# A change to a kernel

A Trainium2 kernel in Tile. Each change is traced through the code before it is run; then its result is given, and at the end why.

## The inputs

From the reference program:

~~~python
kernel_name = 'mk_adaln_ffn_d2_seqx_r8_5d5998'
~~~

The reference program's inputs, by name, type and shape:

~~~text
x: float32 [64, 32, 512]
itok_B_8_3872: int32 [64]
itok_B_2_6: int32 [64]
L0_cond_log_dt: float32 [32]
L0_cond_C: float32 [32, 64, 2]
L0_cond_log_A_real: float32 [32, 64]
L0_cond_A_imag: float32 [32, 64]
L0_cond_D: float32 [32]
L0_ffn_weight: float32 [512, 512]
L0_ffn_lora_A: float32 [8, 512, 16]
L0_ffn_lora_B: float32 [8, 16, 512]
L0_ffn_gw1: float32 [32, 512]
L0_ffn_gb1: float32 [32]
L0_ffn_ln_gamma: float32 [32]
L0_ffn_ln_beta: float32 [32]
L0_ffn_gw2: float32 [8, 32]
L0_ffn_gb2: float32 [8]
L1_cond_W_gate: float32 [1376, 512]
L1_cond_W_up: float32 [1376, 512]
L1_cond_W_down: float32 [512, 1376]
L1_cond_A_gate: float32 [1, 16, 16, 512]
L1_cond_B_gate: float32 [1, 16, 1376, 16]
L1_cond_A_up: float32 [1, 16, 16, 512]
L1_cond_B_up: float32 [1, 16, 1376, 16]
L1_cond_A_down: float32 [1, 16, 16, 1376]
L1_cond_B_down: float32 [1, 16, 512, 16]
L1_ffn_gate_w: float32 [16, 512]
L1_ffn_w_gate_up: float32 [16, 256, 512]
L1_ffn_w_down: float32 [16, 512, 128]
L1_ffn_shared_w_gate_up: float32 [1024, 512]
L1_ffn_shared_w_down: float32 [512, 512]
~~~

## The kernel

This version passes the check below. Parts that the changes do not touch are left out, as marked.

~~~python
from contextlib import ExitStack
import numpy as np
import concourse.bass as bass
import concourse.tile as tile
from concourse import mybir
from concourse._compat import with_exitstack
F32 = mybir.dt.float32
I32 = mybir.dt.int32
AF = mybir.ActivationFunctionType
ALU = mybir.AluOpType
AX = mybir.AxisListType
PSUM = bass.MemoryType.PSUM
DRAM = bass.MemoryType.DRAM
P = 128
B, H, L = 64, 32, 512
NS = 64
TB, NTB = 512, 4
HB = TB // B
NC = L // P
NT = B * H // P
E0, R0, G0 = 8, 16, 32
CAP = int(3.0 * B * H / E0)
F, NF = 1376, 11
E1 = 16
QC = P // 4
NS1 = 4
NTE = 47
NTU = 42
NA, NB = 16, 32
NQ = NA + NB
KW = 640
SLOT = 1536
GB = 8
NG, TG = B // GB, GB * H
HG = GB // 2
RK = 16
TW = HG * RK // 2
DW = L // 2 + 2 * TW
FP = NF * P
BW = L // 2
NJ = (NF + 1) // 2
NQ_A = NC + NJ
AW = 2 * RK * NQ_A
TWO_PI_HI = 6.28125
TWO_PI_LO = 2.0 * np.pi - 6.28125
LN2_HI = 0.693145751953125
LN2_LO = np.log(2.0) - 0.693145751953125
MAGIC = 12582912.0
EDGE = 3.1415925
C_ID, C_ONE, C_POS, C_L, C_R = 0, 128, 256, 304, 308
C_SGN, C_B1, C_B2, C_IOTA = 310, 311, 315, 319
C_OWN = 335
C_HALF = 339
NCONST = 355
D_UP, D_COL, D_TOK = 0, 128, 256
NDISP = 272
# ... lines 57 to 70 left out
    for at, phase in ((C_B1, p < NS), (C_B2, p >= NS)):
# ... lines 72 to 85 left out
def kernel_body(ctx: ExitStack, tc: tile.TileContext, a: dict, out: bass.AP):
    nc = tc.nc
    mm, tt, ts = nc.tensor.matmul, nc.vector.tensor_tensor, nc.vector.tensor_scalar
    stt, red = nc.vector.scalar_tensor_tensor, nc.vector.tensor_reduce
    const = ctx.enter_context(tc.tile_pool(name="const", bufs=1))
    keep = ctx.enter_context(tc.tile_pool(name="keep", bufs=1, side="right"))
    dram = ctx.enter_context(tc.tile_pool(name="dram", bufs=1, space=DRAM))
    ps_mm = ctx.enter_context(tc.tile_pool(name="ps_mm", bufs=2, space=PSUM))
    ps_td = ctx.enter_context(tc.tile_pool(name="ps_td", bufs=2, space=PSUM))
    ps_acc = ctx.enter_context(tc.tile_pool(name="ps_acc", bufs=4, space=PSUM))
    def bank(pool, name):
        return pool.tile([P, TB], F32, tag="bank", name=name)
    def over(x, n):
        return x.unsqueeze(2).to_broadcast([x.shape[0], x.shape[1], n])
    def rows(x, n):
        return x.unsqueeze(1).to_broadcast([x.shape[0], n, x.shape[1]])
    first = ExitStack()
    wl0 = first.enter_context(tc.tile_pool(name="wl0", bufs=1))
    cst = const.tile([P, NCONST], F32, name="cst")
    s4 = wl0.tile([P, 5, H], F32, name="s4")
    nc.sync.dma_start(s4, a["s4"])
    nc.sync.dma_start(cst, a["cst"])
    dsk = wl0.tile([1, H], F32, name="dsk")
    nc.gpsimd.dma_start(dsk, a["dskip"])
    ints = wl0.tile([P, 2, B], I32, name="ints")
    nc.gpsimd.dma_start(ints[:, 0, :], a["length"].partition_broadcast(P))
    nc.gpsimd.dma_start(ints[:, 1, :], a["lora_idx"].partition_broadcast(P))
    row0 = wl0.tile([P, 3 * G0 + E0], F32, name="row0")
    nc.gpsimd.dma_start(row0, a["row0"].partition_broadcast(P))
    gw2 = wl0.tile([G0, E0], F32, name="gw2")
    nc.gpsimd.dma_start(gw2, a["gw2"])
    ag = wl0.tile([P, NC, G0 + P], F32, name="ag")
    nc.gpsimd.dma_start(ag, a["ag"])
    gw = const.tile([P, NC, QC], F32, name="gw")
    nc.gpsimd.dma_start(gw, a["gw"])
    ident = cst[:, C_ID : C_ID + P]
    ones = cst[:, C_ONE : C_ONE + P]
    def col(i):
        return cst[:, i : i + 1]
    def top2(v, oh, best, low, pool):
        t, n = v.shape[1], v.shape[2]
        iota = rows(cst[:, C_IOTA : C_IOTA + n], t)
        at = pool.tile([P, t], F32, tag="top_at", name="top_at")
        cand = pool.tile([P, t, n], F32, tag="top_cand", name="top_cand")
        rest = pool.tile([P, t, n], F32, tag="top_rest", name="top_rest")
# ... lines 131 to 140 left out
    xall = keep.tile([P, NC, H, B], F32, name="xall")
# ... lines 142 to 144 left out
    w0 = wl0.tile([P, NC + 1, L], F32, name="w0")
    nc.sync.dma_start(w0, a["w0"])
    kpad = dram.tile([H, KW], F32, name="kpad")
    intf = wl0.tile([P, 2, B], F32, name="intf")
    mlen = wl0.tile([P, NC, B], F32, name="mlen")
# ... lines 150 to 153 left out
    wcond = cond.enter_context(tc.tile_pool(name="wcond", bufs=1, side="right"))
    lora = cond.enter_context(tc.tile_pool(name="lora", bufs=2, side="right"))
    stream = cond.enter_context(tc.tile_pool(name="stream", bufs=4, side="right"))
    sums_d = dram.tile([NF, P, 4 * BW], F32, name="sums_d")
    shared_d = dram.tile([P, 3 * BW], F32, name="shared_d")
    blocks = {}
    def fetch(n):
        g, j = divmod(n, NF)
        blocks[n] = stream.tile([P, 7 * BW], F32, tag="w", name=f"w_{n}")
        if g == 0:
            nc.sync.dma_start(blocks[n][:, 0 : 4 * BW], a["cw"][j])
        else:
            nc.sync.dma_start(blocks[n][:, 0 : 3 * BW], a["cw"][j][:, 0 : 3 * BW])
            nc.sync.dma_start(blocks[n][:, 3 * BW :], sums_d[j])
    def block(n, i):
        return blocks[n][:, i * BW : (i + 1) * BW]
    def combine(n):
        a11, a12, a22, a21, s2, s3, s4 = (block(n, i) for i in range(7))
        tt(s3, a11, a21, ALU.subtract)
        tt(a21, a21, a22, ALU.add)
        tt(s2, a21, a11, ALU.subtract)
        tt(s4, a12, s2, ALU.subtract)
        (nc.gpsimd if n < 2 else nc.sync).dma_start(sums_d[n], blocks[n][:, 3 * BW :])
    wn = wcond.tile([P, NF, 2, DW], F32, name="wn")
    room = [
        [lora.tile([P, 2 * FP], F32, tag="wb", name="kgen"), 2 * FP],
        [lora.tile([P, 2, NC, P], F32, tag="wr", name="kgen_more", bufs=1).rearrange("p k c t -> p (k c t)"), NC * 2 * P],
    ]
    def small(n=H):
        part = next(r for r in room if r[1] >= n)
        part[1] -= n
        return part[0][:, part[1] : part[1] + n]
    def by_head(n, k):
        return small(n * k).rearrange("p (n k) -> p n k", k=k)
    zero = small(P - 1)[:H]
    nc.gpsimd.memset(zero, 0.0)
    nc.gpsimd.dma_start(kpad[:, 0 : P - 1], zero)
    def run(*streams):
        while streams:
            streams = [x for x in streams if next(x, run) is not run]
    def exp_parts(x, n):
# ... lines 195 to 205 left out
        return m, s.bitcast(F32)
    def sine(o, theta, k, at):
        if at is None:
            yield ts(k, theta, 1.0 / (2 * np.pi), MAGIC, ALU.mult, ALU.add)
            yield ts(k, k, MAGIC, None, ALU.subtract)
        else:
            yield ts(k, theta, 1.0 / (2 * np.pi), col(at + 1), ALU.mult, ALU.add)
            yield ts(k, k, MAGIC, MAGIC, ALU.add, ALU.subtract)
        yield stt(o, k, -TWO_PI_HI, theta, ALU.mult, ALU.add)
        yield stt(o, k, -TWO_PI_LO, o, ALU.mult, ALU.add)
        if at is None:
            yield ts(o, o, -EDGE, EDGE, ALU.max, ALU.min)
            nc.scalar.activation(o, o, AF.Sin)
        else:
            yield ts(o, o, col(at + 2), col(at + 3), ALU.max, ALU.min)
            nc.scalar.activation(o, o, AF.Sin, bias=col(at))
    a_im, c_both = s4[:, 2, :], s4[:, 3:5, :]
    start = small(1)
# ... lines 224 to 226 left out
    def exponential(o, x):
        m, s = yield from exp_parts(x, H)
        yield stt(o, m, 1.0, s, ALU.add, ALU.mult)
    run(exponential(dt, s4[:, 0, :]), exponential(a_re, s4[:, 1, :]))
    im, nre = small(), small()
    tt(im, a_im, dt, ALU.mult)
    stt(nre, a_re, -1.0, dt, ALU.mult, ALU.mult)
    pos = cst[:, C_POS : C_POS + NQ]
    dec, th, kk, sn1 = (by_head(HB, NQ) for _ in range(4))
    kk2, sn2 = by_head(HB, NA), by_head(HB, NA)
    th3, k3, sn3 = (by_head(2, H) for _ in range(3))
    ksb = by_head(HB, NB)
    p_re, q_im = small(), small()
    class Kernels:
        def __init__(self, q):
            self.q, self.hs = q, slice(q * HB, (q + 1) * HB)
        def decays(self):
            tt(dec, over(nre[:, self.hs], NQ), rows(pos, HB), ALU.mult)
            nc.scalar.activation(dec, dec, AF.Exp)
        def angles(self):
            yield tt(th, over(im[:, self.hs], NQ), rows(pos, HB), ALU.mult)
            yield from sine(sn1, th, kk, C_B1)
        def more_angles(self):
            yield from sine(sn2, th[:, :, 0:NA], kk2, C_B2)
        def weighed(self):
            hs, self.wk = self.hs, kk2
            yield tt(sn1[:, :, NA:NQ], sn1[:, :, NA:NQ], dec[:, :, NA:NQ], ALU.mult)
            yield tt(self.wk, sn1[:, :, 0:NA], over(p_re[:, hs], NA), ALU.mult)
            yield tt(sn2, sn2, over(q_im[:, hs], NA), ALU.mult)
            yield tt(self.wk, self.wk, sn2, ALU.add)
            yield tt(self.wk, self.wk, dec[:, :, 0:NA], ALU.mult)
        def products(self):
            self.kp = bank(ps_td, f"kp_{self.q}")
            for i in range(HB):
                mm(self.kp[:NA, i * NB : (i + 1) * NB], self.wk[:, i, :], sn1[:, i, NA:NQ], start=True, stop=True)
        def to_memory(self):
            hs = self.hs
            nc.vector.tensor_copy(ksb[:NA], self.kp[:NA, 0 : HB * NB].rearrange("a (h b) -> a h b", b=NB))
            tt(ksb[0:1, :, 0], ksb[0:1, :, 0], dsk[:, hs], ALU.add)
            to = kpad[hs, P - 1 : P - 1 + L].rearrange("h (a b) -> a h b", b=NB)
            nc.scalar.dma_start(to, ksb[:NA])
        def steps(self):
            yield self.decays()
            yield from self.angles()
            yield from self.more_angles()
            yield from self.weighed()
    early = Kernels(0)
    rden, t0, t1 = small(), small(), small()
    def angles():
        yield early.decays()
        yield nc.vector.tensor_copy(th3[:, 0, :], im)
        yield ts(th3[:, 1, :], im, 0.5, None, ALU.mult)
        yield from sine(sn3, th3, k3, None)
        yield from early.angles()
        yield from early.more_angles()
        yield tt(t0, a_re, a_re, ALU.mult)
        yield tt(t1, a_im, a_im, ALU.mult)
        yield tt(t0, t0, t1, ALU.add)
        yield nc.vector.reciprocal(rden, t0)
        yield ts(rden, rden, 2.0, None, ALU.mult)
    def product(out, x, re, im, sign=1):
        yield tt(by_re, x, rows(re, 2), ALU.mult)
        yield tt(by_im, x, rows(im, 2), ALU.mult)
        parts = by_re[:, 0, :], by_im[:, 1, :]
        yield tt(out[0], *parts[::sign], ALU.subtract)
        yield tt(out[1], by_re[:, 1, :], by_im[:, 0, :], ALU.add)
    v, by_re, by_im = (by_head(2, H) for _ in range(3))
    def coefficients():
        m, s = yield from exp_parts(nre, H)
        e1, cm1, n_re, n_im, w0, w1 = (small() for _ in range(6))
        yield tt(e1, m, s, ALU.mult)
# ... lines 298 to 301 left out
        yield tt(n_re, n_re, cm1, ALU.add)
        yield from product((v[:, 0, :], v[:, 1, :]), c_both, n_re, n_im)
        yield from product((w0, w1), v, a_re, a_im, -1)
        yield stt(p_re, w0, col(C_SGN), rden, ALU.mult, ALU.mult)
        yield tt(q_im, w1, rden, ALU.mult)
    run(angles(), coefficients())
    run(early.weighed())
    early.products()
    nc.vector.tensor_copy(intf, ints)
    early.to_memory()
    for _ in range(5):
        mm(bank(ps_mm, "unread"), ident, xT[0][:, 0, :], start=True, stop=True)
    for j in range(NC):
        ts(mlen[:, j, :], intf[:, 0, :], col(C_L + j), None, ALU.is_gt)
    row_a, row_b = const.tile([P, B], I32, name="row_a"), const.tile([P, 3, NG], I32, name="row_b")
    own = wl0.tile([P, 3, NG], I32, name="own")
    rows_f = wl0.tile([P, B + 3 * NG], F32, name="rows_f")
    nc.gpsimd.dma_start(own, a["lora_own"])
    def table_rows():
        ts(rows_f[:, 0:B], intf[:, 1, :], float(P), col(C_L), ALU.mult, ALU.add)
        nc.vector.tensor_copy(row_a, rows_f[:, 0:B])
        nc.vector.tensor_copy(rows_f[:, B:], own.rearrange("p k g -> p (k g)"))
        up, down = rows_f[:, B : B + 2 * NG], rows_f[:, B + 2 * NG :]
        ts(up, up, float(RK), col(C_R), ALU.mult, ALU.add)
        ts(down, down, float(RK), col(C_R + 1), ALU.mult, ALU.add)
        nc.vector.tensor_copy(row_b.rearrange("p k g -> p (k g)"), rows_f[:, B:])
    class Adapters:
        def __init__(self, g):
            self.g, self.step = g, 0
            self.wa = lora.tile([P, GB, AW], F32, tag="wa", name=f"wa_{g}", bufs=1)
            self.wb = lora.tile([P, 2 * FP], F32, tag="wb", name=f"wb_{g}")
            self.wd = lora.tile([P, L], F32, tag="wd", name=f"wd_{g}")
        def rows(self, n):
            g = self.g
            for i in range(self.step, min(self.step + n, GB + 3)):
                if i < GB:
                    at = bass.IndirectOffsetOnAxis(ap=row_a[:, g * GB + i : g * GB + i + 1], axis=0)
                    to, src = self.wa[:, i, :], a["la"]
                else:
                    k = i - GB
                    at = bass.IndirectOffsetOnAxis(ap=row_b[:, k, g : g + 1], axis=0)
                    to, src = self.wd, a["ld"]
                    if k < 2:
                        to, src = self.wb[:, k * FP : (k + 1) * FP], a["lb"]
                nc.vector.memset(to[:, 0:1], 0.0)
                nc.gpsimd.indirect_dma_start(to, None, src, at)
            self.step += n
        def all(self):
            return self.wa.rearrange("p b (i q) -> p b i q", q=NQ_A), self.wb, self.wd
    def columns(g, j):
        lo = j // NJ * RK
        src = got[g][0][:, :, lo : lo + RK, NC + j % NJ].rearrange("p (h s b) r -> p s h b r", h=2, s=2)
        for half in range(2):
            at = half * (TW + L // 2)
            to = wn[:, j, :, at : at + TW].rearrange("p s (b r) -> p s b r", r=RK)
            nc.vector.tensor_copy(to, src[:, :, half])
    def gathered_down(g):
        wr = lora.tile([P, 2, NC, P], F32, tag="wr", name=f"wr_{g}", bufs=1)
        for half in range(2):
            to = wr[:, half].rearrange("p c (k b r) -> p k c b r", k=2, b=HG)
            for k in range(2):
                src = got[g][0][:, half * HG : (half + 1) * HG, k * RK : (k + 1) * RK, 0:NC]
                nc.scalar.copy(to[:, k], src.rearrange("p b r c -> p c b r"))
        return wr
    x1d = dram.tile([NTB, P, NC, TB], F32, name="x1d")
    yd = dram.tile([NTE * P, L], F32, name="yd")
    with tc.tile_pool(name="l0", bufs=1) as l0, tc.tile_pool(name="l0b", bufs=2) as l0b:
        hg = l0.tile([P, NT, G0], F32, name="hg")
        none = l0.tile([P, P], F32, name="none")
        tmp = [l0.tile([P, 4, P], F32, name=f"tmp_{tb}") for tb in range(NTB)]
        mu, var, rstd, nw = (l0.tile([P, NT], F32, name=x) for x in ("mu", "var", "rstd", "nw"))
        gates = l0.tile([P, NT, E0], F32, name="gates_sb")
        oh, best = l0.tile([P, 2, NT, E0], F32, name="oh0"), l0.tile([P, 2, NT], F32, name="best0")
        sg = l0.tile([P, 2, NT], F32, name="sg0")
        cn = bank(ps_acc, "counts")
        def convolved(tb, hl, yT):
            h = tb * HB + hl
            if h % 2 == 0:
                g = l0b.tile([P, 2, L], F32, tag="g", name=f"g_{h}", bufs=3)
                for i, n in ((0, 1), (1, 1)) if h == 0 else ((0, 2),):
                    src = kpad.offset + (h + i) * KW
                    src = bass.AP(tensor=kpad.tensor, offset=src, ap=[[1, P], [KW, n], [1, L]])
                    load = nc.sync.dma_start(g[:, i : i + n, :], src)
                if hl == HB - 2 and tb > 0:
                    with tc.issue_after(load.ins):
                        for n in ((0, 1), (2, 3), ())[tb - 1]:
                            fetch(n)
                        for j in range((tb - 1) * 4, min(tb * 4, NF)):
                            nc.sync.dma_start(wn[:, j, :, TW : TW + L // 2], a["cn"][j])
                if h == HB - 2:
                    with tc.issue_after(load.ins):
                        for later in range(1, NTB):
                            nc.sync.dma_start(xT[later], a["xT"][later])
                toeplitz.append(g)
            g = toeplitz[-1]
            y = bank(ps_mm, f"y_{h}")
            cols = slice(hl * B, (hl + 1) * B)
            for d in range(NC):
                mm(
                    y[:, d * B : NC * B],
                    g[:, h % 2, d * P : (d + 1) * P],
                    xT[tb][:, 0 : NC - d, cols],
                    start=(d == 0),
                    stop=(d == NC - 1),
                )
            tt(yT[:, :, cols], y[:, 0 : NC * B].rearrange("p (c b) -> p c b", b=B), mlen, ALU.mult)
            if tb in (1, 2):
                coming[0].rows(1)
        def by_tokens(tb, yT):
            for i in range(4):
                n = tb * 4 + i
                gt = bank(ps_td, f"gt_{n}")
                for c in range(NC):
                    mm(
                        gt[:, 0 : G0 + P],
                        yT[:, c, i * P : (i + 1) * P],
                        ag[:, c, :],
                        start=(c == 0),
                        stop=(c == NC - 1),
                    )
                tt(hg[:, n, :], gt[:, 0:G0], row0[:, 0:G0], ALU.add)
                nc.scalar.copy(tmp[tb][:, i, :], gt[:, G0 : G0 + P])
        def normed(tb):
            ns = slice(tb * 4, tb * 4 + 4)
            h, m, v, r, w = hg[:, ns, :], mu[:, ns], var[:, ns], rstd[:, ns], nw[:, ns]
            sq = l0b.tile([P, 4, G0], F32, tag="sq", name=f"sq_{tb}", bufs=1)
# ... lines 428 to 443 left out
        def turned(tb):
            tr = bank(ps_td, f"hgT_{tb}")
            for i in range(4):
                nc.tensor.transpose(tr[:G0, i * P : (i + 1) * P], hg[:, tb * 4 + i, :], ident)
            hT = l0b.tile([P, TB], F32, tag="tw", name=f"hT_{tb}")
            nc.scalar.copy(hT[:G0], tr[:G0, :])
            return hT
        def gated(tb, hT):
            gp = bank(ps_td, f"gates_{tb}")
            for i in range(4):
                mm(gp[:, i * E0 : (i + 1) * E0], hT[:G0, i * P : (i + 1) * P], gw2, start=True, stop=True)
            return gp
        def chosen(tb, gp):
            ns = slice(tb * 4, tb * 4 + 4)
            to = gates[:, ns, :]
            tt(to, gp[:, 0 : 4 * E0].rearrange("p (n e) -> p n e", e=E0), rows(row0[:, 3 * G0 :], 4), ALU.add)
            run(top2(to, oh[:, :, ns, :], best[:, :, ns], -1e30, l0))
        def counted(tb):
            for n in range(tb * 4, tb * 4 + 4):
                mm(cn[:, 0 : 2 * E0], ones, oh[:, :, n, :], start=(n == 0), stop=(n == NT - 1))
        def main(yT, ps, o, cs=range(NC)):
            for c in cs:
                mm(
                    ps,
                    w0[:, c, o * P : (o + 1) * P],
                    yT[:, c, :],
                    start=(c == 0),
                    stop=(c == NC - 1),
                )
        def added(tb, o, ps):
            tt(xT[tb][:, o, :], xT[tb][:, o, :], ps, ALU.add)
        toeplitz, coming = [], []
        for tb in range(NTB):
            if tb == 1:
                coming.append(Adapters(0))
                got = [coming[0].all()]
            yT = l0b.tile([P, NC, TB], F32, tag="yT", name=f"yT_{tb}")
            later = Kernels(tb + 1) if tb + 1 < NTB else None
            steps = later.steps() if later is not None else iter(())
            for hl in range(HB):
                convolved(tb, hl, yT)
                next(steps, None)
                next(steps, None)
                if hl == 1 and tb > 0:
                    counted(tb - 1)
                if tb == NTB - 1:
                    for j in range(hl, NF, HB):
                        columns(0, j)
            by_tokens(tb, yT)
            run(steps)
            if tb == 2:
                wr = gathered_down(0)
            ps = [bank(ps_acc, f"main_{tb}_{o}") for o in range(2)]
            main(yT, ps[0], 0)
            if later is not None:
                later.products()
            normed(tb)
            if later is not None:
# ... lines 502 to 514 left out
            if tb == NTB - 1:
                nc.scalar.activation(l0.tile([P, 1], F32, name="one_exp"), col(C_SGN), AF.Exp)
# ... lines 517 to 537 left out
        allowed = l0.tile([P, 2, E0], F32, name="allowed")
# ... lines 539 to 548 left out
        wgt = l0.tile([P, NT * E0], F32, name="wgt")
        tt(wgt, oh[:, 0, :, :].rearrange("p n e -> p (n e)"), oh[:, 1, :, :].rearrange("p n e -> p (n e)"), ALU.add)
        def weighed(tb):
            flat = tmp[tb].rearrange("p i (e r) -> p (i e) r", r=R0)
            tt(flat, flat, over(wgt[:, tb * 4 * E0 : (tb + 1) * 4 * E0], R0), ALU.mult)
        def across(tb):
            tr = bank(ps_td, f"tmpT_{tb}")
            for i in range(4):
                nc.tensor.transpose(tr[:, i * P : (i + 1) * P], tmp[tb][:, i, :], ident)
            tw = l0b.tile([P, TB], F32, tag="tw", name=f"tw_{tb}")
            nc.scalar.copy(tw, tr)
            return tw
        def raised(tb, tw):
            for o in range(NC):
                up = bank(ps_acc, f"lora_{tb}_{o}")
                mm(up, w0[:, NC, o * P : (o + 1) * P], tw, start=True, stop=True)
                added(tb, o, up)
            nc.gpsimd.dma_start(x1d[tb], xT[tb])
# ... lines 567 to 571 left out
        for tb in range(NTB):
# ... lines 573 to 578 left out
    zd = dram.tile([NT * P, L], F32, name="zd")
    wshared = ctx.enter_context(tc.tile_pool(name="wshared", bufs=1))
    sw = [wshared.tile([P, SLOT], F32, name=f"sw_{j}") for j in range(NS1)]
    for j in range(NS1):
        nc.sync.dma_start(sw[j], a["sw"][j])
    glu = ctx.enter_context(tc.tile_pool(name="glu", bufs=2))
    rt = ctx.enter_context(tc.tile_pool(name="rt", bufs=1))
    disp = rt.tile([P, NDISP], F32, name="disp")
    nc.gpsimd.dma_start(disp, a["disp"])
    lg = rt.tile([P, NT, E1], F32, name="lg")
    oh = rt.tile([P, 2, NT, E1], F32, name="oh")
    best, shr = rt.tile([P, 2, NT], F32, name="best"), rt.tile([P, 2, NT], F32, name="shr")
    mx, sm = rt.tile([P, NT], F32, name="mx"), rt.tile([P, NT], F32, name="sm")
    both = rt.tile([P, NT, E1], F32, name="both")
    posi = rt.tile([P, 2, NT], I32, name="posi")
    tok = rt.tile([P, NTE + 1], I32, name="tok")
    of_tile = rt.tile([1, NTE + 1], I32, name="of_tile")
    zT = xT
    NE = NT * E1
    def logits(q):
        lp = bank(ps_td, f"lp_{q}")
        for c in range(NC):
            for n in range(NTB):
                mine = xall[:, c, n * HB : (n + 1) * HB, q * 16 : (q + 1) * 16]
                mm(lp[n * QC : (n + 1) * QC, 0:P], gw[:, c, :], mine, start=(c == 0), stop=(c == NC - 1))
        lt = glu.tile([P, TB], F32, tag="si", name=f"lt_{q}")[:, 0:P]
        nc.scalar.copy(lt, lp[:, 0:P])
        return lt
    def by_tokens(q, lt):
        lp = bank(ps_td, f"lpt_{q}")
        nc.tensor.transpose(lp[:, 0:P], lt, ident)
        to = lg[:, q * NTB : (q + 1) * NTB, :]
        nc.vector.tensor_copy(to, lp[:, 0:P].rearrange("p (n e) -> p n e", e=QC)[:, :, 0:E1])
    def chosen(q):
# ... lines 613 to 627 left out
        tt(both[:, ns, :], o[:, 0, :, :], o[:, 1, :, :], ALU.add)
    def gate_up(ps, tb, j, which, cs=range(NC), bs=slice(0, B)):
        to = ps.rearrange("p (h b) -> p h b", b=B)[:, :, bs]
        for c in cs:
            i = which * L + c * P
            mine = xall[:, c, tb * HB : (tb + 1) * HB, bs]
            mm(to, sw[j][:, i : i + P], mine, start=(c == 0), stop=(c == NC - 1))
    halves, differences = [], []
    def differ(g):
        b11, b12, b21, b22 = (xall[:, k : k + 2, :, lo : lo + HG] for k in (0, 2) for lo in (g * GB, g * GB + HG))
        halves.append((b11, b12, b21, b22))
        t = l1.tile([P, 4, 2, P], F32, tag="t", name=f"t_{g}")
        t1, t2, t3, t4 = (t[:, i].rearrange("p c (h b) -> p c h b", b=HG) for i in range(4))
        differences.append([t[:, i] for i in range(4)])
        tt(t1, b12, b11, ALU.subtract)
        tt(t2, b22, t1, ALU.subtract)
        tt(t3, b22, b12, ALU.subtract)
        tt(t4, b21, t2, ALU.subtract)
    def combine_shared(j):
        if j == NS1 - 1:
            ssw.append(l1.tile([P, 4 * BW], F32, tag="t", name="ssw_made"))
        a11, a12, a21, a22 = (sw[j][:, i * BW : (i + 1) * BW] for i in range(4))
        s2, s3, s4 = (ssw[j - 1][:, i * BW : (i + 1) * BW] for i in range(3))
        tt(s3, a11, a21, ALU.subtract)
        tt(a21, a21, a22, ALU.add)
        tt(s2, a21, a11, ALU.subtract)
        tt(s4, a12, s2, ALU.subtract)
        if j == NS1 - 1:
            nc.sync.dma_start(shared_d, ssw[j - 1][:, 0 : 3 * BW])
    def by_blocks(to, n, i, x):
        for c in range(2):
            mm(to, block(n, i)[:, c * P : (c + 1) * P], x[:, c], start=(c == 0), stop=(c == 1))
    def adapted(g, j, r, wb):
        to = l1.tile([P, 4, 4, P], F32, tag="lo", name=f"los_{g}_{j}", bufs=1)
# ... lines 662 to 675 left out
    kept = ctx.enter_context(tc.tile_pool(name="kept", bufs=1))
    ssw = [kept.tile([P, 3 * BW], F32, name=f"ssw_{j}") for j in range(1, NS1 - 1)]
    l1s = ExitStack()
    l1 = l1s.enter_context(tc.tile_pool(name="l1c", bufs=2))
    def batches(g, c, half=None):
        lo, n = (g * GB, GB) if half is None else (g * GB + half * HG, HG)
        return xall[:, c, :, lo : lo + n]
    def ranks(g, wr):
        ps = bank(ps_td, f"r_{g}")
# ... lines 685 to 693 left out
        r = l1.tile([P, 2, P], F32, tag="r", name=f"rs_{g}")
# ... lines 695 to 698 left out
    def features(half):
        return slice(TW, DW - TW) if half == 0 else slice(0, L // 2)
    class Group:
        def __init__(self, g):
            self.g = g
            self.zp = [[bank(ps_acc, f"zp_{g}_{half}_{s}") for s in range(2)] for half in range(2)]
        def down(self, j, at):
            for half in range(2):
                lo = half * TW
                for s in range(2):
                    mm(
                        self.zp[half][s][:, 0 : DW - TW],
                        at[:, 1 - half, :],
                        wn[:, j, s, lo : lo + DW - TW],
                        start=(j == 0),
                        stop=(j == NF - 1),
                    )
        def own(self):
# ... lines 717 to 726 left out
            self.zt = [l1.tile([P, L], F32, tag="zt", name=f"zt_{self.g}_{half}", bufs=3) for half in range(2)]
# ... lines 728 to 731 left out
        def turn_own(self):
            ps = bank(ps_td, f"rdt_{self.g}")
            nc.tensor.transpose(ps[:, 0:P], rdm, ident)
            self.rd = l1.tile([P, P], F32, tag="rd", name=f"rd_{self.g}")
            nc.scalar.copy(self.rd, ps[:, 0:P])
        def adapt(self):
            zls = [bank(ps_td, f"zl_{self.g}_{half}") for half in range(2)]
            for half, zl in enumerate(zls):
                mine = slice(half * P // 2, (half + 1) * P // 2)
                mm(zl, self.rd[mine], got[self.g][2][mine], start=True, stop=True)
            for half, zl in enumerate(zls):
                zt = self.zt[half]
                tt(zt, zt, zl, ALU.add)
                n = self.g * 2 + half
                nc.sync.dma_start(zd[n * P : (n + 1) * P, :], zt)
        def turn(self):
            for half in range(2):
                ps = bank(ps_td, f"ztp_{self.g}_{half}")
                for c in range(NC):
                    nc.tensor.transpose(ps[:, c * P : (c + 1) * P], self.zt[half][:, c * P : (c + 1) * P], ident)
                lo = self.g * GB + half * HG
                copy = (nc.vector.tensor_copy, nc.scalar.copy)[half]
                copy(xall[:, :, :, lo : lo + HG], ps.rearrange("p (c h b) -> p c h b", c=NC, b=HG))
    r = ranks(0, wr)
    differ(0)
    rdm = l1.tile([P, GB * RK], F32, name="rdm", bufs=1)
    past = None
    for g in range(NG):
        wa, wb, wd = got[g]
        this = Group(g)
        before = None
        for j in range(NF):
# ... lines 764 to 776 left out
            gu = l1.tile([P, 4, P], F32, tag="gu", name=f"gus_{g}_{j}")
# ... lines 778 to 793 left out
            si = glu.tile([P, TB], F32, tag="si", name=f"si_{g}_{j}")[:, 0:TG]
            nc.scalar.activation(si, flat[:, 0:TG], AF.Silu)
            at = glu.tile([P, TB], F32, tag="at", name=f"at_{g}_{j}")[:, 0:TG]
# ... lines 797 to 840 left out
    TH = TB // 2
    def quarters(tb):
        return [xT[tb][:, k : k + 2, lo : lo + TH] for k in (0, 2) for lo in (0, TH)]
    def differing(tb, t):
        b11, b12, b21, b22 = quarters(tb)
        yield tt(t[0], b12, b11, ALU.subtract)
        yield tt(t[1], b22, t[0], ALU.subtract)
        yield tt(t[2], b22, b12, ALU.subtract)
        yield tt(t[3], b21, t[1], ALU.subtract)
    def in_place_of(tb):
        return [xT[tb][:, i, :].rearrange("p (c t) -> p c t", c=2) for i in range(4)]
    def seven(tb, j, banks, si, at, done):
        b11, b12, b21, b22 = quarters(tb)
        t1, t2, t3, t4 = diffs[tb]
        gate, up = (x.rearrange("p (k t) -> p k t", k=2) for x in (si, at))
        def products(k, *parts):
            ps = bank(banks[k % len(banks)], f"sgu_{tb}_{j}_{k}").rearrange("p (k t) -> p k t", k=2)
            for i, (w, x) in enumerate(parts):
                w = sw[j][:, w * BW :] if w < 4 else ssw[j - 1][:, (w - 4) * BW :]
                for c in range(2):
                    mm(ps[:, i, :], w[:, c * P : (c + 1) * P], x[:, c, :], start=(c == 0), stop=(c == 1))
            return ps
        ps = products(0, (0, b11), (4, t2))
        nc.scalar.copy(gate, ps)
        tt(gate[:, 1], gate[:, 1], gate[:, 0], ALU.add)
        ps = products(1, (3, t4), (5, t3))
        tt(up, ps, rows(gate[:, 1], 2), ALU.add)
        tt(up[:, 0], up[:, 0], ps[:, 1], ALU.add)
        done("gate", j)
        ps = products(2, (1, b21), (6, b22))
        tt(gate, gate, ps, ALU.add)
        ps = products(3, (2, t1))
        tt(gate[:, 1], gate[:, 1], ps[:, 0], ALU.add)
        tt(up[:, 1], up[:, 1], ps[:, 0], ALU.add)
    diffs = {}
    def shared(tb, behind=None, midway=None, hooks=None, first=None):
        op = []
        hooks = hooks or {}
        def done(*step):
            if step in hooks:
                hooks[step]()
        def down(j, at):
            if j == 0:
                op.extend(bank(ps_acc, f"op_{tb}_{o}") for o in range(NC))
            for o in range(NC):
                i = 2 * L + o * P
                mm(op[o], sw[j][:, i : i + P], at, start=(j == 0), stop=(j == NS1 - 1))
            done("down", j)
        before = None
        for j in range(NS1):
            if j > 0:
                si = glu.tile([P, TB], F32, tag="si", name=f"ssi_{tb}_{j}")
                at = glu.tile([P, TB], F32, tag="at", name=f"sat_{tb}_{j}")
                seven(tb, j, (ps_mm,) if hooks else (ps_mm, ps_mm, ps_td, ps_td), si, at, done)
                pair = [si, at]
            elif first is not None:
                pair = first()
            else:
                banks = ps_mm if hooks else (ps_mm, ps_td)[j % 2]
                pair = []
                for which in range(2):
                    pair.append(bank(banks, f"sgu_{tb}_{j}_{which}"))
                    gate_up(pair[-1], tb, j, which)
                    if which == 0:
                        done("gate", j)
            done("products", j)
            if j == 0:
                si = glu.tile([P, TB], F32, tag="si", name=f"ssi_{tb}_{j}")
                at = glu.tile([P, TB], F32, tag="at", name=f"sat_{tb}_{j}")
            nc.scalar.activation(si, pair[0], AF.Silu)
            product = tt(at, si, pair[1], ALU.mult)
            if j == 0 and tb == 1:
                diffs[tb] = in_place_of(0)
                run(differing(tb, diffs[tb]))
            if j == 0:
                x1 = pools[tb // 2].tile([P, NC, TB], F32, tag="acc", name=f"x1_{tb}")
                nc.sync.dma_start(x1, x1d[tb])
                acc.append(x1)
            done("up", j)
            if behind is not None:
                with tc.issue_after(product.ins):
                    behind(j)
            if before is not None:
                down(j - 1, before)
            before = at
            if j == 1 and midway is not None:
                midway()
        down(NS1 - 1, before)
        for o in range(NC):
            tt(x1[:, o, :], x1[:, o, :], op[o], ALU.add)
    def begun():
# ... lines 932 to 941 left out
        wbig = wide.enter_context(tc.tile_pool(name="wbig", bufs=1, side="right"))
        wall.append(wbig.tile([P, E1, SLOT], F32, name="wall"))
# ... lines 944 to 948 left out
        pools.append(ctx.enter_context(tc.tile_pool(name="early", bufs=2)))
        sums = routing.enter_context(tc.tile_pool(name="ssw", bufs=1))
        ssw[-1] = sums.tile([P, 3 * BW], F32, name="ssw_last")
        nc.gpsimd.dma_start(ssw[-1], shared_d)
        lt = logits(NG // 2 - 1)
        gate_up(pair[0], 0, 0, 0, bs=last)
        gate_up(pair[1], 0, 0, 1, bs=last)
        by_tokens(NG // 2 - 1, lt)
        t = pools[0].tile([P, NC, TB], F32, tag="acc", name="t_0").rearrange("p i (c t) -> p i c t", c=2)
        diffs[0] = [t[:, i] for i in range(4)]
        run(differing(0, diffs[0]))
        return pair
    def summed(x, n, step):
        pad, s, k = n // 2 * step, 1, 0
        while s < n:
            d = s * step
            tt(x[:, 1 - k, pad:], x[:, k, pad:], x[:, k, pad - d : pad + n * step - d], ALU.add)
            s, k = 2 * s, 1 - k
        return x[:, k, pad:]
    class Places:
        def __init__(self):
            rw = routing.enter_context(tc.tile_pool(name="rtw", bufs=1))
            self.rb = routing.enter_context(tc.tile_pool(name="rtb", bufs=2))
            self.cum = rw.tile([P, 2, NE // 2 + NE], F32, name="cum")
            self.tot, self.place = rw.tile([P, NE], F32, name="tot"), rw.tile([P, NT, E1], F32, name="place")
            self.cut = rw.tile([P, 2, E1 // 2 + E1], F32, name="cut")
            self.ntl, self.base = rw.tile([P, E1], F32, name="ntl"), rw.tile([P, E1], F32, name="base")
            self.pos, self.til, self.off = (rw.tile([P, 2, NT], F32, name=x) for x in ("pos", "til", "off"))
            self.owner = rw.tile([1, NTE + 1], F32, name="owner")
            nc.vector.memset(self.cum[:, :, 0 : NE // 2], 0.0)
            nc.vector.memset(self.cut[:, :, 0 : E1 // 2], 0.0)
            self.made = []
# ... lines 981 to 1002 left out
        def positions(self):
            pos, til, off, place = self.pos, self.til, self.off, self.place
            for k in range(2):
                tt(oh[:, k, :, :], oh[:, k, :, :], place, ALU.mult)
                red(pos[:, k, :], oh[:, k, :, :], AX.X, ALU.add)
            nc.vector.tensor_copy(posi, pos)
            ts(til, pos, 1.0 / P, -0.5 + 0.5 / P, ALU.mult, ALU.add)
            ts(til, til, MAGIC, MAGIC, ALU.add, ALU.subtract)
            stt(off, til, -float(P), pos, ALU.mult, ALU.add)
        def owners(self):
            past = self.cum[0:1].rearrange("p k n -> p (k n)").rearrange("p (t e) -> p t e", e=E1)
            at = disp[0:1, D_COL : D_COL + NTE + 1]
            tt(past, over(at, E1), rows(self.ends[0:1, :], NTE + 1), ALU.is_ge)
            red(self.owner, past, AX.X, ALU.add)
            ts(self.owner, self.owner, E1 - 1.0, None, ALU.min)
            nc.vector.tensor_copy(of_tile, self.owner)
            nc.vector.tensor_copy(of_tile[:, NTE : NTE + 1], self.ends[0:1, E1 - 1 : E1])
        def one_hot(self, i):
            k, ns = i % 2, slice(i // 2 * 4, i // 2 * 4 + 4)
            at_row = self.rb.tile([P, 4, P], F32, tag="at_row", name=f"at_row_{i}")
            at = disp[:, D_COL : D_COL + P]
            tt(at_row, rows(at, 4), over(self.off[:, k, ns], P), ALU.is_equal)
            in_tile = self.rb.tile([P, 4, NTE + 1], F32, tag="in_tile", name=f"in_tile_{i}")
            tt(in_tile, rows(at[:, 0 : NTE + 1], 4), over(self.til[:, k, ns], NTE + 1), ALU.is_equal)
            ids = disp[:, D_TOK + i // 2 * 4 : D_TOK + i // 2 * 4 + 4]
            tt(in_tile, in_tile, over(ids, NTE + 1), ALU.mult)
            self.made.append((at_row, in_tile))
# ... lines 1030 to 1043 left out
    NQ_L = 2 * NT // 4
    last_choice = chosen(NG // 2 - 1)
    def half_chosen():
        next(last_choice)
        next(last_choice)
    def begin_places():
        run(last_choice)
        places.append(Places())
        counted.append(places[0].counts())
    counted = []
    def listing(i):
        def both_engines():
            if i < NQ_L:
                places[0].one_hot(i)
            if i > 0:
                places[0].listed(i - 1)
        return both_engines
    def wflat():
        return wall[0].rearrange("p e s -> p (e s)")
    def gathered(t):
        zr = pool_of[0].tile([P, L], F32, tag="zr", name=f"zr_{t}", bufs=3)
        nc.gpsimd.indirect_dma_start(
            zr, None, zd[:, :], bass.IndirectOffsetOnAxis(ap=tok[:, t : t + 1], axis=0)
        )
        return zr
    def turned(t, zr):
        ps = bank(ps_td, f"zrp_{t}")
        for c in range(NC):
            nc.tensor.transpose(ps[:, c * P : (c + 1) * P], zr[:, c * P : (c + 1) * P], ident)
        x = pool_of[0].tile([P, NC, P], F32, tag="zx" if mm_of[0] is ps_mm else "zr", name=f"zx_{t}", bufs=2 if mm_of[0] is ps_mm else 3)
        nc.scalar.copy(x.rearrange("p c t -> p (c t)"), ps)
        return x
    def weights_of(t):
        return nc.tensor.snap(nc.tensor.value_load(of_tile[0:1, t : t + 1], min_val=0, max_val=E1 - 1) * SLOT)
    def gated(t, x, start):
        ps = bank(mm_of[0], f"egu_{t}")
        for c in range(NC):
            mm(ps[:, 0:256], x[:, c, :], wflat()[:, bass.ds(start + c * 256, 256)], start=(c == 0), stop=(c == NC - 1))
        si = pool_of[0].tile([P, P], F32, tag="esi", name=f"esi_{t}")
        nc.scalar.activation(si, ps[:, 0:P], AF.Silu)
        at = pool_of[0].tile([P, P], F32, tag="eat", name=f"eat_{t}")
        tt(at, si, ps[:, P : 2 * P], ALU.mult)
        return at
    flips = []
    def flipped(t, at):
        ps = bank(acc_of[0], f"eap_{t}")
        nc.tensor.transpose(ps[:, 0:P], at, ident)
        x = pool_of[0].tile([P, P], F32, tag="eax", name=f"eax_{t}")
        flips.append(nc.vector.tensor_copy(x, ps[:, 0:P]))
        return x
    def lowered(t, start, x):
        ps = bank(acc_of[0], f"ey_{t}")
        mm(ps, x, wflat()[:, bass.ds(start + 1024, L)], start=True, stop=True)
        y = pool_of[0].tile([P, L], F32, tag="ey", name=f"eys_{t}")
        nc.vector.tensor_copy(y, ps)
        nc.sync.dma_start(yd[t * P : (t + 1) * P, :], y)
    def worked(lo, hi, x=None, spare=iter(())):
        x = turned(lo, gathered(lo)) if x is None else x
        late, start, later = None, weights_of(lo), None
        for t in range(lo, hi):
            at = gated(t, x, start)
            if t + 1 < hi:
                later = weights_of(t + 1)
                x = turned(t + 1, gathered(t + 1))
            if late is not None:
                lowered(*late)
            late = (t, start, flipped(t, at))
            start = later
            if t >= 4:
                with tc.issue_after(flips[-1].ins):
                    next(spare, None)
        lowered(*late)
    experts, pool_of, ahead, acc_of, mm_of = ExitStack(), [], [], [ps_acc], [ps_mm]
    def more():
        routing.close()
        pool_of.append(experts.enter_context(tc.tile_pool(name="ex", bufs=2)))
        ahead.append(turned(0, gathered(0)))
        used = nc.values_load(of_tile[0:1, NTE : NTE + 1], min_val=0, max_val=NTE)
        acc_of[0] = mm_of[0] = ps_td
        with tc.If(used > NTU):
            worked(NTU, NTE)
        acc_of[0], mm_of[0] = ps_acc, ps_mm
    hooks = {
        ("up", 0): half_chosen,
        ("gate", 1): begin_places,
        ("down", 0): lambda: next(counted[0]),
        ("gate", 2): lambda: next(counted[0]),
        ("up", 2): lambda: (next(counted[0]), places[0].positions()),
        ("gate", 3): lambda: places[0].owners(),
        ("up", 3): listing(0),
    }
    shared(0, hooks=hooks, first=begun)
    steps = [("gate", 0), ("up", 0), ("gate", 1), ("up", 1), ("down", 0), ("gate", 2), ("up", 2), ("down", 1)]
    shared(1, hooks={("products", NS1 - 1): more} | {s: listing(i + 1) for i, s in enumerate(steps)})
    ordered.close()
    def last_differences():
        for tb in range(2, NTB):
            diffs[tb] = in_place_of(3 - tb)
            yield from differing(tb, diffs[tb])
    worked(0, NTU, ahead[0], spare=last_differences())
    experts.close()
    wide.close()
    pools.append(ctx.enter_context(tc.tile_pool(name="late_acc", bufs=2, side="right")))
    late = ctx.enter_context(tc.tile_pool(name="late", bufs=1, side="right"))
    ssw[-1] = late.tile([P, 3 * BW], F32, name="ssw_late")
    nc.sync.dma_start(ssw[-1], shared_d)
    with tc.tile_pool(name="fin", bufs=NT) as fin:
        order = [q * NTB + tb for tb in range(NTB) for q in range(NTB)]
        pairs = []
        def rows_of(lo, hi, held=True):
            for n in order[lo:hi]:
                g = [fin.tile([P, L], F32, tag=f"g{k}", name=f"g{k}_{n}", bufs=(NT, 6)[k]) for k in range(2)]
                for k in range(2):
                    if held:
                        nc.vector.memset(g[k][:, 0:1], 0.0)
                    at = bass.IndirectOffsetOnAxis(ap=posi[:, k, n : n + 1], axis=0)
                    nc.gpsimd.indirect_dma_start(g[k], None, yd[:, :], at)
                pairs.append(g)
        def weighed(lo, hi):
            for i in range(lo, hi):
                n, g = order[i], pairs[i]
                ts(g[0], g[0], shr[:, 0, n : n + 1], None, ALU.mult)
                stt(g[0], g[1], shr[:, 1, n : n + 1], g[0], ALU.mult, ALU.add)
        cuts = (0, 0, 3, 6, 9, 13, NT)
        def sums(j):
            weighed(cuts[j], cuts[j + 1])
            rows_of(3 * (j + 1), min(3 * (j + 2), NT))
        rows_of(0, 3, held=False)
        shared(2, behind=sums)
        def routed():
            for tb in range(NTB):
                for o in range(NC):
                    ps = bank((ps_mm, ps_td)[o % 2], f"moe_{tb}_{o}")
                    by_head = ps.rearrange("p (h b) -> p h b", b=B)
                    for q in range(4):
                        src = pairs[tb * 4 + q][0][:, o * P : (o + 1) * P]
                        nc.tensor.transpose(by_head[:, :, q * 2 * GB : (q + 1) * 2 * GB], src, ident)
                    tt(acc[tb][:, o, :], acc[tb][:, o, :], ps, ALU.add)
                    if tb < NTB - 1:
                        nc.sync.dma_start(out[tb, :, o, :], acc[tb][:, o, :])
        shared(3, behind=lambda j: sums(4 + j) if j < 2 else None, midway=routed)
        for o in range(NC):
            nc.sync.dma_start(out[3, :, o, :], acc[3][:, o, :])
def _layout(v):
    n = {k: np.asarray(x) for k, x in v.items()}
    def chunks(w, reverse=False):
        w = w.reshape(NC, P, -1)
        return (w[:, ::-1] if reverse else w).transpose(1, 0, 2)
    def reversed_cols(w):
        return w.reshape(w.shape[0], -1, P)[:, :, ::-1].reshape(w.shape)
# ... lines 1194 to 1203 left out
    own = np.stack([np.tile(own[:, 0], 2), np.tile(own[:, 1], 2), own.reshape(NG, GB)])
# ... lines 1205 to 1212 left out
    def padded(w):
        return np.concatenate([w, np.zeros((NF * P - F, w.shape[1]), w.dtype)]).reshape(NF, P, -1)
    gate, up = (
        padded(n[f"L1_cond_{name}"]).reshape(NF, P, NC, P)[..., ::-1].transpose(0, 3, 2, 1).reshape(NF, P, 2, BW)
        for name in ("W_gate", "W_up")
    )
    a["cw"] = np.concatenate([gate[:, :, 0], gate[:, :, 1], up[:, :, 1], up[:, :, 0]], 2)
    a["cn"] = padded(n["L1_cond_W_down"].T).reshape(NF, P, 2, L // 2)
    def by_row(w, nk):
        return w.reshape(E1, RK, nk, P).transpose(0, 3, 1, 2)
# ... lines 1223 to 1231 left out
    def whole(gu, dn):
        return gu.reshape(2, P, NC, P), reversed_cols(dn.T)
# ... lines 1234 to 1247 left out
def kernel(**inputs):
# ... lines 1249 to 1252 left out
    for name, x in _layout(inputs).items():
        arrays[f"in_{name}"] = x
        aps[name] = nc.dram_tensor(f"in_{name}", x.shape, mybir.dt.from_np(x.dtype), kind="ExternalInput").ap()
    out = nc.dram_tensor("out", (NTB, P, NC, TB), F32, kind="ExternalOutput").ap()
# ... lines 1257 to 1262 left out
~~~

## The check

Each version is built for the chip and then run in the instruction-level simulator with its race detector on. The run must end, and the outputs must be finite and agree with the reference within bounds. A version can fail by a data race, a semaphore race, a deadlock, NaN or inf, wrong values, a read of memory that it has not written, or a refusal by the build. The simulator fills memory that was never written with NaN and refuses most reads of bytes that still belong to an earlier tile. Tile gives a tile its slot at its first write; tiles of one tag take their slots in the order in which the code first writes them, while other ready work may be reordered; a deadlock over slots is found when the kernel is built. The race detector takes semaphore waits and drains, with what follows from them, as order. Queue order serves between TensorE's matmuls and transposes, except in the row-tile case below; on another engine it does not order a compute instruction's write after an earlier compute instruction's read, whatever the distance. It also counts as data races, when nothing orders them, two engines on one PSUM bank and 32-partition quadrant, reads included; two matmuls from different row tiles of one tiling mode into one bank and quadrant; and two Pool instructions in which different Q7 cores both read or both write the same 16 partitions, the cores being counted from each operand's start partition. A wait on an engine's compute instruction covers its earlier compute instructions. Most reads of SBUF or PSUM bytes last written under another tensor's name are refused, padding included.

## Change 1, to the kernel above

~~~diff
--- before.py
+++ after.py
@@ -235,20 +235,24 @@
     dec, th, kk, sn1 = (by_head(HB, NQ) for _ in range(4))
     kk2, sn2 = by_head(HB, NA), by_head(HB, NA)
     th3, k3, sn3 = (by_head(2, H) for _ in range(3))
-    ksb = by_head(HB, NB)
+    held = by_head(HB, NB)
     p_re, q_im = small(), small()
     class Kernels:
-        def __init__(self, q):
-            self.q, self.hs = q, slice(q * HB, (q + 1) * HB)
+        def __init__(self, h, n=HB):
+            self.n, self.hs = n, slice(h, h + n)
+            self.room = [x[:, h % HB : h % HB + n] for x in (dec, th, kk, sn1, kk2, sn2)]
         def decays(self):
-            tt(dec, over(nre[:, self.hs], NQ), rows(pos, HB), ALU.mult)
+            dec = self.room[0]
+            tt(dec, over(nre[:, self.hs], NQ), rows(pos, self.n), ALU.mult)
             nc.scalar.activation(dec, dec, AF.Exp)
         def angles(self):
-            yield tt(th, over(im[:, self.hs], NQ), rows(pos, HB), ALU.mult)
+            th, kk, sn1 = self.room[1:4]
+            yield tt(th, over(im[:, self.hs], NQ), rows(pos, self.n), ALU.mult)
             yield from sine(sn1, th, kk, C_B1)
         def more_angles(self):
-            yield from sine(sn2, th[:, :, 0:NA], kk2, C_B2)
+            yield from sine(self.room[5], self.room[1][:, :, 0:NA], self.room[4], C_B2)
         def weighed(self):
+            dec, _, _, sn1, kk2, sn2 = self.room
             hs, self.wk = self.hs, kk2
             yield tt(sn1[:, :, NA:NQ], sn1[:, :, NA:NQ], dec[:, :, NA:NQ], ALU.mult)
             yield tt(self.wk, sn1[:, :, 0:NA], over(p_re[:, hs], NA), ALU.mult)
@@ -256,12 +260,13 @@
             yield tt(self.wk, self.wk, sn2, ALU.add)
             yield tt(self.wk, self.wk, dec[:, :, 0:NA], ALU.mult)
         def products(self):
-            self.kp = bank(ps_td, f"kp_{self.q}")
-            for i in range(HB):
-                mm(self.kp[:NA, i * NB : (i + 1) * NB], self.wk[:, i, :], sn1[:, i, NA:NQ], start=True, stop=True)
+            self.kp = bank(ps_td, f"kp_{self.hs.start}")
+            for i in range(self.n):
+                mm(self.kp[:NA, i * NB : (i + 1) * NB], self.wk[:, i, :], self.room[3][:, i, NA:NQ], start=True, stop=True)
         def to_memory(self):
-            hs = self.hs
-            nc.vector.tensor_copy(ksb[:NA], self.kp[:NA, 0 : HB * NB].rearrange("a (h b) -> a h b", b=NB))
+            hs, n = self.hs, self.n
+            ksb = held[:, hs.start % HB : hs.start % HB + n]
+            nc.vector.tensor_copy(ksb[:NA], self.kp[:NA, 0 : n * NB].rearrange("a (h b) -> a h b", b=NB))
             tt(ksb[0:1, :, 0], ksb[0:1, :, 0], dsk[:, hs], ALU.add)
             to = kpad[hs, P - 1 : P - 1 + L].rearrange("h (a b) -> a h b", b=NB)
             nc.scalar.dma_start(to, ksb[:NA])
@@ -270,10 +275,10 @@
             yield from self.angles()
             yield from self.more_angles()
             yield from self.weighed()
-    early = Kernels(0)
+    early, second = Kernels(0, HB - 2), Kernels(HB - 2, 2)
     rden, t0, t1 = small(), small(), small()
     def angles():
-        yield early.decays()
+        yield Kernels(0).decays()
         yield nc.vector.tensor_copy(th3[:, 0, :], im)
         yield ts(th3[:, 1, :], im, 0.5, None, ALU.mult)
         yield from sine(sn3, th3, k3, None)
@@ -309,10 +314,14 @@
     early.products()
     nc.vector.tensor_copy(intf, ints)
     early.to_memory()
+    run(second.angles(), second.more_angles())
+    for j in range(NC):
+        ts(mlen[:, j, :], intf[:, 0, :], col(C_L + j), None, ALU.is_gt)
+    run(second.weighed())
     for _ in range(5):
         mm(bank(ps_mm, "unread"), ident, xT[0][:, 0, :], start=True, stop=True)
-    for j in range(NC):
-        ts(mlen[:, j, :], intf[:, 0, :], col(C_L + j), None, ALU.is_gt)
+    second.products()
+    second.to_memory()
     row_a, row_b = const.tile([P, B], I32, name="row_a"), const.tile([P, 3, NG], I32, name="row_b")
     own = wl0.tile([P, 3, NG], I32, name="own")
     rows_f = wl0.tile([P, B + 3 * NG], F32, name="rows_f")
@@ -478,7 +487,7 @@
                 coming.append(Adapters(0))
                 got = [coming[0].all()]
             yT = l0b.tile([P, NC, TB], F32, tag="yT", name=f"yT_{tb}")
-            later = Kernels(tb + 1) if tb + 1 < NTB else None
+            later = Kernels((tb + 1) * HB) if tb + 1 < NTB else None
             steps = later.steps() if later is not None else iter(())
             for hl in range(HB):
                 convolved(tb, hl, yT)
@@ -860,15 +869,16 @@
                 for c in range(2):
                     mm(ps[:, i, :], w[:, c * P : (c + 1) * P], x[:, c, :], start=(c == 0), stop=(c == 1))
             return ps
-        ps = products(0, (0, b11), (4, t2))
+        ps = products(0, (0, b11), (6, b22))
         nc.scalar.copy(gate, ps)
-        tt(gate[:, 1], gate[:, 1], gate[:, 0], ALU.add)
-        ps = products(1, (3, t4), (5, t3))
-        tt(up, ps, rows(gate[:, 1], 2), ALU.add)
-        tt(up[:, 0], up[:, 0], ps[:, 1], ALU.add)
+        ps = products(1, (1, b21), (4, t2))
+        tt(up[:, 0], gate[:, 0], ps[:, 1], ALU.add)
+        tt(gate[:, 0], gate[:, 0], ps[:, 0], ALU.add)
+        tt(gate[:, 1], gate[:, 1], up[:, 0], ALU.add)
         done("gate", j)
-        ps = products(2, (1, b21), (6, b22))
-        tt(gate, gate, ps, ALU.add)
+        ps = products(2, (3, t4), (5, t3))
+        tt(up[:, 1], up[:, 0], ps[:, 1], ALU.add)
+        tt(up[:, 0], up[:, 1], ps[:, 0], ALU.add)
         ps = products(3, (2, t1))
         tt(gate[:, 1], gate[:, 1], ps[:, 0], ALU.add)
         tt(up[:, 1], up[:, 1], ps[:, 0], ALU.add)
@@ -953,10 +963,10 @@
         lt = logits(NG // 2 - 1)
         gate_up(pair[0], 0, 0, 0, bs=last)
         gate_up(pair[1], 0, 0, 1, bs=last)
-        by_tokens(NG // 2 - 1, lt)
         t = pools[0].tile([P, NC, TB], F32, tag="acc", name="t_0").rearrange("p i (c t) -> p i c t", c=2)
         diffs[0] = [t[:, i] for i in range(4)]
         run(differing(0, diffs[0]))
+        by_tokens(NG // 2 - 1, lt)
         return pair
     def summed(x, n, step):
         pad, s, k = n // 2 * step, 1, 0
@@ -1117,7 +1127,7 @@
     def more():
         routing.close()
         pool_of.append(experts.enter_context(tc.tile_pool(name="ex", bufs=2)))
-        ahead.append(turned(0, gathered(0)))
+        ahead.append(gathered(0))
         used = nc.values_load(of_tile[0:1, NTE : NTE + 1], min_val=0, max_val=NTE)
         acc_of[0] = mm_of[0] = ps_td
         with tc.If(used > NTU):
@@ -1134,7 +1144,9 @@
     }
     shared(0, hooks=hooks, first=begun)
     steps = [("gate", 0), ("up", 0), ("gate", 1), ("up", 1), ("down", 0), ("gate", 2), ("up", 2), ("down", 1)]
-    shared(1, hooks={("products", NS1 - 1): more} | {s: listing(i + 1) for i, s in enumerate(steps)})
+    def first_turned():
+        ahead[0] = turned(0, ahead[0])
+    shared(1, hooks={("products", NS1 - 1): more, ("down", NS1 - 2): first_turned} | {s: listing(i + 1) for i, s in enumerate(steps)})
     ordered.close()
     def last_differences():
         for tb in range(2, NTB):
~~~

### Trace

1. The hunks in order.
 - `ksb` becomes `held`, same size and same place among the `small` allocations. `Kernels` takes a first head and a count, and works on slices `x[:, h % HB : h % HB + n]` of `dec, th, kk, sn1, kk2, sn2`. `products` loops over `self.n`, and `to_memory` slices by it.
 - `early` is heads 0-5 and `second` is heads 6-7; `angles()` calls `Kernels(0).decays()`.
 - `second` runs after `early.to_memory()`, and `mlen` moves up. It uses a new ps_td bank `kp_6`.
 - In the tb loop, `Kernels((tb + 1) * HB)`.
 - `seven` regroups its seven products over four banks.
 - `begun` moves `by_tokens` after `differing`.
 - `more` only gathers tile 0; `first_turned` turns it at ("down", 2) of `shared(1)`.

2. Slices. HB = 512 // 64 = 8. `early`: h % 8 = 0, n = 6, slice 0:6, hs 0:6. `second`: slice 6:8, hs 6:8. Later ones: h = 8, 16, 24 give slice 0:8 and hs 8:16, 16:24, 24:32, the ranges that q = 1..3 gave. `over(nre[:, hs], NQ)` is [P, n, 48] and `rows(pos, self.n)` matches it.

3. Who writes `dec` for heads 6 and 7, since `second.decays()` is never called? `yield Kernels(0).decays()` has n = 8, hs 0:8, and so writes all of `dec[:, 0:8]` with its Exp. `early.weighed` only reads `dec[:, 0:6]`, and `second.weighed` reads `dec[:, 6:8]`. They are written once before both.

4. `run(second.angles(), second.more_angles())` interleaves. Does `more_angles` read `th` too early? In the first round the list comprehension advances `angles` first, tracing `tt(th, ...)` over 6:8, and only then traces `ts(k, theta, ...)` reading `th[:, 6:8, 0:16]`. The scratch is distinct: `kk`, `sn1` against `kk2`, `sn2`. Each final Sin is traced when the generator is exhausted, within `run`. After that, `weighed` overwrites `kk2` as `wk`, when `sine` has finished with it. `p_re` and `q_im` come from `coefficients`, complete since the earlier `run`.

5. `second.products()`: i = 0, 1 write `kp[:16, 0:32]` and `[:16, 32:64]`, from `self.wk[:, i]` and `self.room[3][:, i, NA:NQ]`. ps_td has two slots, and `kp_0` and `kp_6` are the first tiles there that the printed lines show. `to_memory` copies `0 : 64` into `held[:, 6:8]`, adds `dsk[:, 6:8]` on partition 0, and sends [16, 2, 32] to `kpad[6:8, 127:639]`. Shapes agree on both sides. The bytes of `held[:, 0:6]` that the first DMA may still be reading are not written; the later full write `held[:, 0:8]` is a tracked write after read.

6. Coverage of `kpad`: loads at h = 0, 1 (separately), 2, 4 read heads 0-5, and h = 6 reads heads 6-7, columns 0 to 638. Columns 127-638 come from the two stores and 0-126 from the zero DMA. All are traced before the first load. `mlen` needs `intf`, whose copy stands above `early.to_memory()`.

7. Do removed names survive anywhere? `self.q` has no printed use left, and `ksb` only as a local name in `to_memory`; lines 502-514, where `later` is used again, are left out and are not guessed at.

8. `seven`, algebra. After `combine_shared`, weights are 0 = a11, 1 = a12, 2 = S1 = a21 + a22, 3 = a22, 4 = S2, 5 = S3, 6 = S4. Call P1 = a11·b11, P2 = a12·b21, P3 = S4·b22, P4 = a22·t4 (t4 = b21 − t2), P5 = S1·t1, P6 = S2·t2, P7 = S3·t3.
 - The old code gives gate = [P1+P2, P1+P6+P3+P5] and up = [P1+P6+P7+P4, P1+P6+P7+P5].
 - New: gate = [P1, P3]. Bank 1 is [P2, P6]. `up[:, 0]` = P1+P6, reading `gate[:, 0]` before the next line makes it P1+P2. `gate[:, 1]` = P3+P1+P6.
 - Bank 2 is [P4, P7]. `up[:, 1]` = P1+P6+P7, then `up[:, 0]` = that + P4. Bank 3 adds P5 to `gate[:, 1]` and `up[:, 1]`.
 The four results equal the old ones.

9. Are these legal, and is everything initialised? Each `tt` has at most one PSUM input, as the Trainium skill requires of a VectorE instruction. `up` is `at`: half 0 is first written before bank 2, half 1 at bank 2, and both before `pair = [si, at]` is read. In a bank, the half i = 0 finishes its two matmuls before the start of i = 1; the Trainium skill says a start clears bits and not data, so the finished half stays. With hooks the four banks rotate over two ps_mm slots, each consumed before the slot is needed two products later.

10. `begun`: can `differing` before `by_tokens` block? `differing` reads `xT[0]` and writes `t_0`; it uses no PSUM, so the ps_td order `lp`, `lpt` is unchanged. `lt` lives in `glu`, not in a pool whose space `t_0` could be waiting for. `lg` is still written before `half_chosen` at ("up", 0), since `first()` returns earlier than that hook.

11. Hook order for the turn. In `shared(1)` at j = 3: `done("products", 3)` calls `more`, then ("up", 3), then `down(2, before)` ends with `done("down", 2)` and calls `first_turned`. So `ahead[0]` holds `zr_0` by then. `steps` holds ("down", 0) and ("down", 1) but not ("down", 2), so no dictionary key is overwritten. `worked(0, NTU, ahead[0], ...)` is evaluated after `shared(1)`, when `ahead[0]` is `zx_0`. `mm_of[0]` is ps_mm again, so `zx_0` still takes tag "zx". The turn's bank is ps_td, while the four `op` tiles hold ps_acc; no clash.

12. Slot pressure: `zr_0` now stays live across the `tc.If`, where `worked(42, 47)` uses tag "zr" (bufs = 3) for both `zr_t` and `zx_t`. Does that leave a cycle? Two slots remain.
 - t = 42: `zr_42` takes slot 1 and `zx_42` slot 2. `gated(42)` reads `zx_42`. `zr_43` takes slot 1, free after the transposes of 42. `zx_43` takes slot 2, free after `gated(42)`, which is earlier on the PE.
 - t = 44: `zr_45` follows `zr_44`'s transposes, `zx_45` follows `gated(44)`.
 - t = 46 is the last and fetches nothing.
 Every wait points backwards.

13. Step 12 needs slots to be taken as they fall free; strict rotation would send `zr_43` to `zr_0`'s slot, released only after the If, and hang the build. The printed kernel decides this: `cn` in ps_acc (four slots) is first written by `counted(0)` during tb = 1 and accumulates until n = NT − 1 = 15, after the tb loop reaches its last block, while `main_1_*`, `main_2_*` and `main_3_*` pass through the same tag. Under rotation one of those would need `cn`'s slot. Allocation is therefore from free slots.

14. `routing.close()` still precedes the "ex" pool. `zx_0`'s later first write still follows the old tiles. The transposes of `zr_0` follow its gather by a tracked read after write. No tile was added there, and the only extra tile anywhere is one PSUM bank in an existing tag.

15. Weighing: the algebra, head coverage and hook order all close. The riskiest new access is `zr_0` held over the If; two free slots and `gated(t)` preceding `zx_{t+1}` close it. The left-out lines that use `later` remain a small doubt. The forecast is that the version passes.

Verdict before the run: it passes the check (chance of passing: 90 in 100).

### Result

The version deadlocked.

~~~text
DeadlockException: Deadlock detected!
Tile zr_42_6529 (needed by I-6528, BassTileConditionalBlock from kernel.py::1133) is waiting for a slot of tag 'zr' of pool 'ex' (bufs=3); only 1 of that tag's slots is held (by zr_0_6510), but this control-flow block can't start until as many are free as its body uses.
If the tiles on a line above must be live at the same time, raise bufs= for their tag or give some of them another tag.
  line 1269, in kernel: with tile.TileContext(nc) as tc:
~~~

## Trying a fix

The message says that `zr_42`, needed by the `tc.If` block, waits because `zr_0` holds one of the three slots of tag `zr` in pool `ex`. The block must find as many slots free as its body uses before it starts. That body runs with `mm_of[0]` set to `ps_td`, so `zr_t` and `zx_t` share tag `zr` and use all three. The line that set it off is `ahead.append(gathered(0))`: the tile is now read only by `first_turned`, traced after the block, and its turn writes a `ps_td` bank, which comes behind the block's banks of the same tag, so it cannot be released first. A repair can keep `zr_0` out of the body's tags. Tag `zx` has two slots of the same 512 floats, unused inside the block: `zr_0` takes one, `zx_0` the other.

~~~diff
--- before.py
+++ after.py
@@ -1072,5 +1072,5 @@
         return wall[0].rearrange("p e s -> p (e s)")
     def gathered(t):
-        zr = pool_of[0].tile([P, L], F32, tag="zr", name=f"zr_{t}", bufs=3)
+        zr = pool_of[0].tile([P, L], F32, tag="zx" if t == 0 else "zr", name=f"zr_{t}", bufs=2 if t == 0 else 3)
         nc.gpsimd.indirect_dma_start(
             zr, None, zd[:, :], bass.IndirectOffsetOnAxis(ap=tok[:, t : t + 1], axis=0)
~~~

With `zr_0` under `zx`, all three `zr` slots are free when the block starts. `zx_0` takes the second `zx` slot, and `zx_1` can take the slot of `zr_0` after the four transposes of tile 0, so no wait points forward. The pool keeps its tags, sizes and total. What remains is a fault in another hunk that the build stopped short of showing, such as the split of the first kernels; the traced values there agree. Chance of passing: 90 in 100.

The patched version passed the check.

The run confirms that the block starts once tile 0's gather is out of its tag, and that the whole version, not run on a chip, passes. It does not prove each other hunk alone. The patch cures the fault for the check and keeps the later turn. It gives up one of the two "zx" slots until tile 0's transposes have read it. No other printed place holds such a tile over a `tc.If`.

## Why change 1 failed

Tile schedules an If body as one unit, and the message adds that as many slots of tag `zr` as the body uses have to be free at its start. Here the body uses all three slots of tag `zr`, so the two that `zr_0` leaves free are too few, however the body reuses them. Before the change `ahead.append(turned(0, gathered(0)))` stood above the If, so the gathered tile was released there and only `zx_0`, in a tag the body leaves alone, crossed it.

On a chip. The build stops while the instructions are being ordered, so no program exists and nothing reaches a chip.

The trace in hindsight. Step 12 went wrong: "Two slots remain" was followed by a walk giving `zr_42`, `zx_42`, `zr_43` their slots one at a time, as if the body's instructions entered the schedule singly. Slots are reused inside the If, since its ten "zr" tiles share three, but it was assumed without checking that the block could start with only two free. The printed `bufs=3`, the shared tag under `ps_td`, and `first_turned` standing after the If showed a tile held across the block with its release behind it.

"Every wait points backwards" is false: the block waits for a tile whose only reader comes later in the code. Step 13 tested only rotation against free slots, which does not decide the matter. Step 11 rightly placed the turn after `more`, but it did not connect that order with the slots the block needs at its start. Step 15 named the right access, `zr_0` held over the If, but rested on step 12.

To carry over. When a change leaves a tile that the body does not use live across a `tc.If` whose body uses the same tag, count the body's slots as needed together at its start, and check that as many are free beside the held tile, or that its last reader can run before the block.
